# A change to a kernel

A Trainium2 kernel in Tile. Each change is traced through the code before it is run; then its result is given, and at the end why.

## The inputs

From the reference program:

~~~python
kernel_name = 'mk_pixart_seq_d4_seqx_r8_29a4b3'
~~~

The reference program's inputs, by name, type and shape:

~~~text
x: float32 [128, 64, 128]
ctx_1024: float32 [128, 64, 128]
cond_1024: float32 [128, 128]
L0_xcond_Wq: float32 [128, 128]
L0_xcond_bq: float32 [128]
L0_xcond_Wkv: float32 [128, 256]
L0_xcond_bkv: float32 [256]
L0_xcond_Wp: float32 [128, 128]
L0_xcond_bp: float32 [128]
L0_xcond_Wss_q: float32 [128, 256]
L0_xcond_bss_q: float32 [256]
L0_xcond_Wss_kv: float32 [128, 256]
L0_xcond_bss_kv: float32 [256]
L1_xcond_W_mod: float32 [128, 768]
L1_xcond_b_mod: float32 [768]
L1_xcond_W_qkv: float32 [128, 384]
L1_xcond_b_qkv: float32 [384]
L1_xcond_W_proj: float32 [128, 128]
L1_xcond_b_proj: float32 [128]
L1_xcond_W_qc: float32 [128, 128]
L1_xcond_b_qc: float32 [128]
L1_xcond_W_kvc: float32 [128, 256]
L1_xcond_b_kvc: float32 [256]
L1_xcond_W_cproj: float32 [128, 128]
L1_xcond_b_cproj: float32 [128]
L1_xcond_W_mlp1: float32 [128, 512]
L1_xcond_b_mlp1: float32 [512]
L1_xcond_W_mlp2: float32 [512, 128]
L1_xcond_b_mlp2: float32 [128]
L2_xcond_w_ada: float32 [128, 1152]
L2_xcond_b_ada: float32 [1152]
L2_xcond_w_qkv: float32 [128, 384]
L2_xcond_b_qkv: float32 [384]
L2_xcond_w_so: float32 [128, 128]
L2_xcond_b_so: float32 [128]
L2_xcond_w_q: float32 [128, 128]
L2_xcond_b_q: float32 [128]
L2_xcond_w_kv: float32 [128, 256]
L2_xcond_b_kv: float32 [256]
L2_xcond_w_co: float32 [128, 128]
L2_xcond_b_co: float32 [128]
L2_xcond_w_m1: float32 [128, 1024]
L2_xcond_b_m1: float32 [1024]
L2_xcond_w_m2: float32 [512, 128]
L2_xcond_b_m2: float32 [128]
L3_xcond_adaln_w: float32 [128, 768]
L3_xcond_adaln_b: float32 [768]
L3_xcond_qkv_w: float32 [128, 384]
L3_xcond_qkv_b: float32 [384]
L3_xcond_sa_proj_w: float32 [128, 128]
L3_xcond_sa_proj_b: float32 [128]
L3_xcond_q_w: float32 [128, 128]
L3_xcond_q_b: float32 [128]
L3_xcond_kv_w: float32 [128, 256]
L3_xcond_kv_b: float32 [256]
L3_xcond_ca_proj_w: float32 [128, 128]
L3_xcond_ca_proj_b: float32 [128]
L3_xcond_fc1_w: float32 [128, 512]
L3_xcond_fc1_b: float32 [512]
L3_xcond_fc2_w: float32 [512, 128]
L3_xcond_fc2_b: float32 [128]
~~~

## The kernel

This version passes the check below. Parts that the changes do not touch are left out, as marked.

~~~python
import math
import random
from contextlib import ExitStack
import concourse.bass as bass
import concourse.tile as tile
from concourse import mybir
from concourse.masks import make_identity
from concourse._compat import with_exitstack
F32 = mybir.dt.float32
AF = mybir.ActivationFunctionType
ALU = mybir.AluOpType
AX = mybir.AxisListType
P = 128
B, S, D = 128, 64, 128
NH, HD = 16, 8
NG = 4
CB = 8
T = CB * S
NCHUNK = B // CB
NT = T // P
NPAIR = CB // 2
N_ATTN = 7
TOPK = 16
MLP = 512
LANES = 8
NJ = MLP // P
TRIES = 48
NSOME = 30
NQBD, NPROB, NVAL = 3, 8, 4
SCALE = 1.0 / math.sqrt(HD)
REC_HI, REC_LO = 2.0**64, 2.0**-100
GONE = -(2.0**126)
BIASES = [
# ... lines 34 to 43 left out
NBIAS = sum(n for _, n in BIASES)
CONDS = [
# ... lines 46 to 51 left out
WEIGHTS = [
# ... lines 53 to 63 left out
MIXED = {
# ... lines 65 to 68 left out
PLAIN = [
# ... lines 70 to 73 left out
GATES = [
# ... lines 75 to 82 left out
PE, DVE, ACT, POOL, SP = "PE", "DVE", "ACT", "POOL", "SP"
class Planned:
    def __init__(self, make, kind, turn):
        self.make, self.kind, self.turn = make, kind, turn
        self.real, self.writer, self.readers, self.ops, self.end = None, None, [], [], 0.0
        self.taken = False
    def __call__(self):
        if self.real is None:
            self.real = self.make()
        return self.real
class Operation:
    def __init__(self, engine, cost, latency, tiles, needs, give, bulk, table, small, within):
        self.engine, self.cost, self.latency = engine, cost, latency
        self.tiles, self.needs, self.give, self.bulk = tiles, needs, give, bulk
        self.table, self.small, self.within = table, small, within
        self.end, self.after = None, []
        self.missing = sum(d.end is None for d in needs)
        self.ready = 0.0
        for d in needs:
            d.after.append(self)
            if d.end is not None:
                self.ready = max(self.ready, d.end + (Plan.HOP if d.engine != engine else 0.0))
class Plan:
    SPARE = 4
    HOP = 150.0
    SWITCH = 1300.0
    IDLE = 1000.0
    SHAPE = 95.0
    BLOCK = 256
    FETCH = 3400.0
    def __init__(self, tc, slots, warm, seed):
        self.tc, self.last, self.warm, self.random = tc, {}, warm, random.Random(seed)
        self.size = slots
        self.free = {kind: [(0.0, k) for k in range(n)] for kind, n in slots.items()}
        self.made, self.next_turn = {}, {}
        self.engine_free = dict.fromkeys((PE, DVE, ACT, POOL, SP), 0.0)
        self.ops = None
        self.table = None
        self.small, self.blocks = 0, [(k, -self.FETCH) for k in range(0, self.BLOCK, 32)]
    def tile(self, make, kind, bufs=None):
        if kind not in self.free:
            self.free[kind] = [(0.0, k) for k in range(bufs)]
        turn = None
        if bufs is not None:
            turn = self.made.get(kind, 0)
            self.made[kind] = turn + 1
        return Planned(make, kind, turn)
    def kept(self, real):
        t = Planned(None, None, None)
        t.real, t.taken = real, True
        return t
    def op(self, engine, cost, outs, ins, give, latency=0.0, bulk=False, table=None, small=0, within=False):
        tiles = list(dict.fromkeys([*outs, *ins]))
        needs = {}
        for t in tiles:
            if t.writer is not None:
                needs[t.writer] = True
        for t in outs:
            needs.update(dict.fromkeys(t.readers))
        o = Operation(engine, cost * self.random.uniform(0.99, 1.01), latency, tiles, needs, give, bulk, table, small, within)
        for t in outs:
            t.writer, t.readers = o, []
        for t in ins:
            if t not in outs:
                t.readers.append(o)
        for t in tiles:
            t.ops.append(o)
        self.ops.append(o)
    def start(self, o, first=True):
        at = self.engine_free[o.engine]
        if o.table not in (None, self.table):
            at += self.SWITCH
        if o.engine == PE and bool(o.small) != bool(self.small):
            at += self.SHAPE
        at = max(at, o.ready)
        want = {}
        for t in o.tiles:
            if not t.taken:
                want.setdefault(t.kind, []).append(t)
        o.want = want
        if want:
            if o.engine == PE:
                seen = {o}
                for t in o.tiles:
                    if t.kind in self.PSUM and not t.taken and not all(self.led(p, seen, want) for p in t.ops):
                        return None
            for kind, tiles in want.items():
                if len(self.free[kind]) < len(tiles) + (0 if first or kind != "some" else self.SPARE):
                    return None
                if tiles[0].turn is not None:
                    first = self.next_turn.get(kind, 0)
                    if sorted(t.turn for t in tiles) != list(range(first, first + len(tiles))):
                        return None
            for t in o.tiles:
                if not t.taken:
                    at = max(at, sorted(self.free[t.kind])[want[t.kind].index(t)][0])
        if o.small:
            at += self.late(o, at)
        return at
    def late(self, o, at, keep=False):
        total = 0.0
        for k, (used, asked) in enumerate(self.blocks):
            waits, n = 0.0, o.small
            while used + n >= self.BLOCK:
                n -= self.BLOCK - used
                there = at + waits + o.cost * (1 - n / o.small)
                waits += max(0.0, asked + self.FETCH - there)
                used, asked = 0, max(there, asked + self.FETCH)
            total += waits
            if keep:
                self.blocks[k] = used + n, asked
        return total / len(self.blocks)
    PSUM = ("mm", "ps", "po")
    def led(self, p, seen, want):
        if p.end is not None or p in seen:
            return True
        if not all(self.led(d, seen, want) for d in p.needs):
            return False
        seen.add(p)
        for t in p.tiles:
            if not t.taken and t not in want.setdefault(t.kind, []):
                want[t.kind].append(t)
        return True
    def give_out(self, o, at):
        idle, fresh = at - self.engine_free[o.engine], None
        for t in [t for tiles in o.want.values() for t in tiles]:
            if not t.taken:
                t.taken = True
                slots = self.free[t.kind]
                empty, t.slot = min(slots)
                slots.remove(min(slots))
                if o.engine == PE and t.kind in self.PSUM:
                    idle, fresh = min(idle, at - empty), fresh or t
                if t.turn is not None:
                    self.next_turn[t.kind] = t.turn + 1
                if self.tc is not None:
                    t()
        if self.tc is not None:
            if fresh and idle > self.IDLE:
                self.in_turn(lambda: self.warm(fresh(), idle / 2))
            self.in_turn(o.give)
        self.table = o.table or self.table
        if o.engine == PE:
            self.small = o.small
            if o.small:
                self.late(o, at, True)
        self.engine_free[o.engine] = at + o.cost
        o.end = at + o.cost + o.latency
        for d in o.after:
            d.missing -= 1
            d.ready = max(d.ready, o.end + (self.HOP if d.engine != o.engine else 0.0))
        for t in o.tiles:
            t.end = max(t.end, o.end)
            if t.kind is not None and all(p.end is not None for p in t.ops):
                self.free[t.kind].append((t.end + self.HOP, t.slot))
    def in_turn(self, give):
        traced = self.tc.nc.cur_bb.bb.instructions
        n = len(traced)
        give()
        behind = mybir.DependencyInfo(mybir.DependencyClass.NoSync, mybir.DependencyReason.DATA)
        for i in self.tc.nc.cur_bb.bb.instructions[n:]:
            if i.engine in self.last:
                self.tc.add_manual_dep(i, self.last[i.engine], behind, reason="in turn")
            self.last[i.engine] = i.name
    WINDOW, AHEAD = 80, 40
    def run(self, lanes, count, ahead=()):
        todo = [[] for _ in lanes] + [[(count, o) for o in ahead]]
        chunk = 0
        while True:
            for n, write in enumerate(lanes):
                if len(todo[n]) <= self.AHEAD and chunk < count:
                    self.ops = []
                    write(chunk)
                    todo[n] += [(chunk, o) for o in self.ops]
                    chunk += 1
            best = None
            oldest = min((ops[0][0] for ops in todo if ops), default=None)
            for n, ops in enumerate(todo):
                for i, (c, o) in enumerate(ops[: self.WINDOW]):
                    if o.missing or best and max(o.ready, self.engine_free[o.engine]) > best[0][0]:
                        continue
                    at = self.start(o, c == oldest or o.within)
                    if at is not None and (best is None or (at, o.bulk, i, c) < best[0]):
                        best = (at, o.bulk, i, c), n, i, o
            if best is None:
                return math.inf if any(todo) else max(self.engine_free.values())
            (at, *_), n, i, o = best
            del todo[n][i]
            self.give_out(o, at)
@with_exitstack
def kernel_body(ctx: ExitStack, tc: tile.TileContext, ins: dict, out: bass.AP, nchunk: int = NCHUNK):
    nc = tc.nc
    const = ctx.enter_context(tc.tile_pool(name="const", bufs=1))
    ps_mm = ctx.enter_context(tc.tile_pool(name="ps_mm", bufs=3, space=bass.MemoryType.PSUM))
    ps_s = ctx.enter_context(tc.tile_pool(name="ps_s", bufs=2, space=bass.MemoryType.PSUM))
    ps_o = ctx.enter_context(tc.tile_pool(name="ps_o", bufs=1, space=bass.MemoryType.PSUM))
    def mm_tile(name):
        return ps_mm.tile([P, T], F32, tag="mm", name=name)
    def mixed(to, of):
        nc.vector.tensor_copy(
            to.rearrange("p (g d h) -> p g h d", g=NG, h=4), of.rearrange("p (g h d) -> p g h d", g=NG, h=4)
        )
    ident = const.tile([P, P], F32, name="ident")
    make_identity(nc, ident)
    ones = const.tile([P, P], F32, name="ones")
    nc.gpsimd.memset(ones, 1.0)
    minus_half = const.tile([P, NT], F32, name="minus_half")
    nc.gpsimd.memset(minus_half, -0.5)
    cond_in = const.tile([P, D], F32, name="cond_in")
    bias_in = const.tile([NBIAS, P], F32, name="bias_in")
    bias = const.tile([P, NBIAS], F32, name="bias")
    mixed_bias = const.tile([P, NBIAS], F32, name="mixed_bias")
    bm1h = const.tile([P, NJ], F32, name="bm1h")
    scT = const.tile([P, B], F32, name="scT")
    dram = ctx.enter_context(tc.tile_pool(name="dram", bufs=1, space=bass.MemoryType.DRAM))
    gates_dram = [dram.tile([B, 2, D], F32, name=f"gates{n}") for n in range(len(GATES))]
    mods, W, plain, col, at = {}, {}, {}, {}, 0
    for name, n in BIASES:
        col[name] = at
        at += n
    for key, _, _, kinds in CONDS:
        for i, kind in enumerate(kinds.split()):
            if kind in ("scale", "shift"):
                mods[key, i] = const.tile([P, B], F32, name=f"mod_{key}_{i}")
    for name, k, n in WEIGHTS:
        W[name] = const.tile([P, n] if k == 1 else [P, k, n], F32, name=f"w_{name}")
    for name, *_ in PLAIN:
        plain[name] = const.tile([P, D], F32, name=f"plain_{name}")
    def bvec(name, i=0):
        return bias[:, col[name] + i : col[name] + i + 1]
    def bmix(name):
        return mixed_bias[:, col[name] : col[name] + 1]
    def prepare(plan, pool, ready):
        plan.ops = []
        op = plan.op
        start = plan.kept(True)
        def scratch(width):
            t = plan.tile(lambda: pool[t.slot][:, :width], "some")
            return t
        def mm(name):
            return plan.tile(lambda: mm_tile(name), "mm")
        ci, bi, th, mb, ph, biases = plan.kept(True), plan.kept(True), scratch(D), scratch(P), mm("ph"), plan.kept(True)
        op(SP, 500, [ci], [], lambda: nc.sync.dma_start(out=cond_in, in_=ins["cond_1024"]), 2000)
        op(SP, 500, [bi], [], lambda: nc.sync.dma_start(out=bias_in, in_=ins["biases"]), 2000)
        op(DVE, 290, [mb], [bi], lambda: mixed(mb()[:NBIAS], bias_in))
        def turn_biases():
            nc.tensor.transpose(ph()[:, :NBIAS], bias_in, ident[:NBIAS, :NBIAS])
            nc.tensor.transpose(ph()[:, P : P + NBIAS], mb()[:NBIAS], ident[:NBIAS, :NBIAS])
        def keep_biases():
            nc.vector.tensor_copy(bias, ph()[:, :NBIAS])
            nc.vector.tensor_copy(mixed_bias, ph()[:, P : P + NBIAS])
            at = col["L2_xcond_b_m1"]
            nc.vector.tensor_scalar(bm1h, bias[:, at : at + NJ], 0.5, None, ALU.mult)
        op(PE, 400, [ph], [bi, mb], turn_biases)
        op(DVE, 600, [biases], [ph], keep_biases)
        pc = mm("pc")
        op(ACT, 320, [th], [ci], lambda: nc.scalar.activation(th(), cond_in, AF.Tanh, scale=0.5))
        def silu():
            nc.vector.scalar_tensor_tensor(th(), th(), 1.0, cond_in, ALU.add, ALU.mult)
            nc.vector.tensor_scalar_mul(th(), th(), 0.5)
        op(DVE, 520, [th], [th, ci], silu)
        op(PE, 220, [pc], [th], lambda: nc.tensor.transpose(pc()[:, :P], th(), ident))
        sc = plan.kept(True)
        op(DVE, 290, [sc], [pc], lambda: nc.vector.tensor_copy(scT, pc()[:, :P]))
        def spread_bias(p, bname, i, start):
            r = col[bname] + i
            nc.tensor.matmul(p, lhsT=ident[:NBIAS, r : r + 1].to_broadcast([NBIAS, P]), rhs=bias_in, start=start, stop=True)
        def added(p, w, b, bv):
            if w is not None:
                nc.tensor.matmul(p, lhsT=bvec(*bv).to_broadcast([P, P]), rhs=W[w], start=True, stop=False)
            spread_bias(p, b, 0, w is None)
        for layer in range(4):
            of, late = f"L{layer}", layer > 1
            dma, queue = (nc.sync, SP) if late else (nc.scalar, ACT)
            parts, weights = [], {}
            for key, wname, bname, kinds in CONDS:
                if not key.startswith(of):
                    continue
                kinds = kinds.split()
                for i0 in range(0, len(kinds), 4):
                    some = kinds[i0 : i0 + 4]
                    cw, p = scratch(len(some) * P), mm("pm")
                    cols = slice(i0 * P, (i0 + len(some)) * P)
                    op(queue, 450, [cw], [], lambda cw=cw, wname=wname, cols=cols: dma.dma_start(
                        out=cw(), in_=ins[wname][:, cols]
                    ), 3500, bulk=late)
                    those = [(i, kind) for i, kind in enumerate(some) if kind in ("scale", "shift")]
                    def products(p=p, cw=cw, those=those):
                        for i, _ in those:
                            nc.tensor.matmul(
                                p()[:, i * P : (i + 1) * P], lhsT=cw()[:, i * P : (i + 1) * P], rhs=scT, start=True, stop=True
                            )
                    def keep(p=p, those=those, key=key, i0=i0, bname=bname):
                        for i, kind in those:
                            b, one = bvec(bname, i0 + i), (1.0, ALU.add) if kind == "scale" else (None,)
                            nc.vector.tensor_scalar(mods[key, i0 + i], p()[:, i * P : (i + 1) * P], b, one[0], ALU.add, *one[1:])
                    done = plan.kept(True)
                    if those:
                        op(PE, 223 * len(those), [p], [cw, sc], products, bulk=late)
                        op(DVE, 350 * len(those), [done], [p, biases], keep, bulk=late)
                        parts.append(done)
                    weights[key, i0] = cw
            ready_w = {}
            for name, k, n in WEIGHTS:
                if not name.startswith(of):
                    continue
                m = MIXED.get(name, 0)
                ready_w[name] = whole = plan.kept(True)
                if m:
                    raw = scratch(m)
                    op(queue, 450, [raw], [], lambda raw=raw, name=name, m=m: dma.dma_start(
                        out=raw(), in_=ins[name][:, :m]
                    ), 3000, bulk=late)
                    def order(raw=raw, name=name, m=m):
                        for i in range(0, m, P):
                            mixed(W[name][:, i : i + P], raw()[:, i : i + P])
                    part = plan.kept(True)
                    op(DVE, 280 * m // P, [part], [raw], order, bulk=late)
                    parts.append(part)
                if m < n:
                    of_w, to = (ins[name][:, m:], W[name][:, m:]) if k == 1 else (
                        ins[name].rearrange("(k p) n -> p k n", p=P), W[name]
                    )
                    op(queue, 450, [whole], [], lambda of_w=of_w, to=to: dma.dma_start(out=to, in_=of_w), 3000, bulk=late)
                    parts.append(whole)
            for name, w, b, bv in PLAIN:
                if name.startswith(of):
                    p, done = mm("pb"), plan.kept(True)
                    op(PE, 450, [p], [ready_w[w], bi, biases], lambda p=p, w=w, b=b, bv=bv: added(p()[:, :D], w, b, bv), bulk=late)
                    op(ACT, 300, [done], [p], lambda p=p, name=name: nc.scalar.copy(plain[name], p()[:, :D]), bulk=late)
                    parts.append(done)
            for n, (key, i, w, b, bv) in enumerate(GATES):
                if key != of:
                    continue
                bname, kinds = next((bname, kinds.split()) for k, _, bname, kinds in CONDS if k == key)
                cw, g, p, done = weights[key, i - i % 4], scratch(2 * D), mm("pg"), plan.kept(True)
                def products(cw=cw, i=i, p=p, bname=bname, w=w, b=b, bv=bv):
                    nc.tensor.matmul(
                        p()[:, :D], lhsT=scT, rhs=cw()[:, i % 4 * P : (i % 4 + 1) * P], start=True, stop=False
                    )
                    spread_bias(p()[:, :D], bname, i, False)
                    added(p()[:, D : 2 * D], w, b, bv and bv)
                def keep(g=g, p=p, half=kinds[i] == "half"):
                    nc.vector.tensor_copy(g()[:, :D], p()[:, :D])
                    nc.vector.tensor_tensor(g()[:, D:], g()[:, :D], p()[:, D : 2 * D], ALU.mult)
                    if half:
                        nc.vector.tensor_scalar_mul(g()[:, :D], g()[:, :D], 0.5)
                op(PE, 900, [p], [cw, sc, bi, biases, *([ready_w[w]] if w else [])], products, bulk=late)
                op(DVE, 600, [g], [p], keep, bulk=late)
                op(SP, 400, [done], [g], lambda n=n, g=g: nc.sync.dma_start(
                    out=gates_dram[n].rearrange("b k d -> b (k d)"), in_=g()
                ), 2500, bulk=late)
                parts.append(done)
            op(SP, 1, [ready[layer]], parts, lambda: None)
        return plan.ops
    x_flat = ins["x"].rearrange("b s d -> (b s) d")
    c_flat = ins["ctx_1024"].rearrange("b s d -> (b s) d")
    o_flat = out.rearrange("b s d -> (b s) d")
    def by_batch(m, c):
        return m[:, c * CB : (c + 1) * CB].unsqueeze(2).to_broadcast([P, CB, S])
    def b3(t):
        return t.rearrange("p (b s) -> p b s", b=CB)
    HW = HD + 1
    def lane(n, plan, work, safe, acc, ready, vblocks, queries, pool):
        op, layer = plan.op, [0]
        def wop(engine, cost, outs, takes, *rest, **how):
            op(engine, cost, outs, [*takes, ready[layer[0]]], *rest, **how)
        def sb(shape, tag, bufs=1):
            name = f"{tag}{n}"
            return plan.tile(lambda: work.tile(shape, F32, tag=name, name=name, bufs=bufs), name, bufs)
        def mm(name):
            return plan.tile(lambda: mm_tile(name), "mm")
        def shared(shape, tag):
            return plan.tile(lambda: work.tile(shape, F32, tag=tag, name=tag, bufs=plan.size[tag]), tag)
        def some(shape):
            def make():
                a = pool[t.slot]
                return a.rearrange("p (a b) -> p a b", a=shape[1]) if len(shape) == 3 else (
                    a.rearrange("p (a b c) -> p a b c", a=shape[1], b=shape[2]) if len(shape) == 4 else a
                )
            t = plan.tile(make, "some")
            return t
        if not safe:
            sums = [plan.kept(a) for a in acc]
        def load(src, c, tag=None, behind=()):
            t = sb([P, NT, D], "x") if tag == "x" else some([P, NT, D])
            op(SP, 100, [t], behind, lambda: nc.sync.dma_start(
                out=t(), in_=src[c * T : (c + 1) * T, :].rearrange("(t p) d -> p t d", p=P)
            ), 4000)
            return t
        def flip(x, name):
            p = mm(name)
            def turn():
                for t in range(NT):
                    nc.tensor.transpose(p()[:, t * P : (t + 1) * P], x()[:, t, :], ident)
            op(PE, 460, [p], [x], turn)
            return p
        def moments(x):
            parts = sb([P, NT, 3], "parts")
            def stats():
                for t in range(0, NT, 2):
                    nc.vector.bn_stats(
                        parts()[:, t : t + 2, :].rearrange("p t k -> p (t k)"),
                        x()[:, t : t + 2, :].rearrange("p t d -> p d t"),
                    )
            op(DVE, 740, [parts], [x], stats)
            return parts
        def normal(x, mv, eps):
            rstd = sb([P, NT], "rstd", 2)
            op(DVE, 238, [rstd], [mv], lambda: nc.vector.tensor_scalar(
                rstd().unsqueeze(2), mv()[:, :, 2:3], 1.0 / D, eps, ALU.mult, ALU.add
            ))
            op(POOL, 1070, [rstd], [rstd], lambda: nc.gpsimd.tensor_tensor(rstd(), rstd(), minus_half, ALU.pow))
            xn = some([P, NT, D])
            def norm():
                for t in range(NT):
                    nc.vector.tensor_scalar(
                        xn()[:, t, :], x()[:, t, :], mv()[:, t, 1:2], rstd()[:, t : t + 1], ALU.subtract, ALU.mult
                    )
            op(DVE, 1480, [xn], [x, mv, rstd], norm)
            return flip(xn, "pn")
        def modulate(h, pn, scale, shift, c):
            wop(DVE, 690, [h], [pn], lambda: nc.vector.tensor_tensor(b3(h()), b3(pn()), by_batch(scale, c), ALU.mult))
            op(POOL, 1080, [h], [h], lambda: nc.gpsimd.tensor_tensor(b3(h()), b3(h()), by_batch(shift, c), ALU.add))
        def ln(x, eps, scale=None, shift=None, c=None):
            mv = moments(x)
            pn = normal(x, mv, eps)
            h = some([P, T])
            if scale is None:
                op(ACT, 585, [h], [pn], lambda: nc.scalar.copy(h(), pn()))
            else:
                modulate(h, pn, scale, shift, c)
            return h, mv
        def attention(hq, hkv, wq, bq, wk, wv, topk=False):
            taken = plan.kept(True)
            pk = mm("pk")
            wop(PE, 865, [pk], [hkv], lambda: nc.tensor.matmul(pk(), lhsT=wk, rhs=hkv(), start=True, stop=True))
            kT = some([P, T])
            op(ACT, 585, [kT], [pk], lambda: nc.scalar.copy(kT(), pk()))
            pq, qbd = mm("pq"), plan.tile(lambda: queries[qbd.slot], "qbd")
            wop(PE, 865, [pq, qbd, taken], [hq], lambda: nc.tensor.matmul(pq(), lhsT=wq, rhs=hq(), start=True, stop=True))
            qT = some([P, T])
            op(ACT, 590, [qT, qbd], [pq], lambda: nc.scalar.activation(qT(), pq(), AF.Identity, bias=bq))
            def spread():
                for j in range(4):
                    nc.sync.dma_start(out=qbd()[j::4, j, :], in_=qT()[j::4, :])
            op(SP, 2900, [qbd], [qT], spread, 2500)
            pv = mm("pv")
            vbuf = plan.tile(lambda: vblocks[vbuf.slot], "values")
            def values():
                for m in range(NPAIR):
                    cols = slice(m * P, (m + 1) * P)
                    nc.tensor.matmul(pv()[:, cols], lhsT=hkv()[:, cols], rhs=wv, start=True, stop=True)
            wop(PE, 900, [pv, vbuf], [hkv, taken], values)
            def keep():
                for b in range(2):
                    rows = slice(b * S, (b + 1) * S)
                    nc.scalar.copy(
                        vbuf()[rows, :, :, b, 0:HD],
                        pv()[rows].rearrange("p (m h d) -> p m h d", m=NPAIR, d=HD),
                    )
            op(ACT, 1200, [vbuf], [pv], keep)
            on = some([P, 2, 2, D])
            recs = sb([P, 2, NH, 2], "rec", 2)
            if topk and not safe:
                counts = sb([P, 8], "counts")
            def probs():
                return [shared([P, 2, 2, 4, S], "prob") for _ in range(2)]
            def weigh(quad):
                pscs = [plan.tile(lambda: ps_s.tile([P, 2, 2, 4 * S], F32, tag="ps", name="ps"), "ps") for _ in range(2)]
                def scores():
                    for u in range(2):
                        for b in range(2):
                            for g in range(NG):
                                bb = quad * 4 + u * 2 + b
                                rows, cols = slice(32 * g, 32 * g + 32), slice(bb * S, (bb + 1) * S)
                                nc.tensor.matmul(
                                    pscs[g // 2]()[b * S : (b + 1) * S, g % 2, u].rearrange("p (h q) -> p h q", h=4),
                                    lhsT=kT()[rows, cols],
                                    rhs=qbd()[rows, :, cols],
                                    start=True,
                                    stop=True,
                                )
                prs = probs()
                op(PE, 1050, [*pscs, *prs, taken], [kT, qbd], scores, small=64)
                for psc, pr in zip(pscs, prs):
                    op(ACT, 1020, [pr], [psc], lambda pr=pr, psc=psc: nc.scalar.activation(
# ... lines 570 to 573 left out
            def weigh_rows(i, prs):
                quad, gp = divmod(i, 2)
                psc = plan.tile(lambda: ps_s.tile([P, 2, 2, 2, 2, S], F32, tag="ps", name="ps"), "ps")
                def scores():
                    for u in range(2):
                        for k in range(2):
                            for b in range(2):
                                for e in range(2):
                                    for gi in range(2):
                                        g, bb = 2 * gp + gi, quad * 4 + u * 2 + b
                                        rows, cols = slice(32 * g, 32 * g + 32), slice(bb * S, (bb + 1) * S)
                                        nc.tensor.matmul(
                                            psc()[e * S : (e + 1) * S, gi, u, k, b],
                                            lhsT=qbd()[rows, 2 * k + e, cols],
                                            rhs=kT()[rows, cols],
                                            start=True,
                                            stop=True,
                                        )
                pr = prs[gp]
                op(PE, 1088, [psc] if gp else [psc, *prs, taken], [kT, qbd], scores, small=128, within=gp > 0)
                exs = []
                for half in range(2):
                    ex = some([P, 8, S])
                    def s8(half=half):
                        return psc().rearrange("p g u k b s -> p (g u k b) s")[:, 8 * half : 8 * half + 8]
# ... lines 599 to 613 left out
                            def take(ex=ex, w=w, m1=m1, m2=m2, j0=j0):
                                rows = range(j0, j0 + 2)
                                for j in rows:
                                    nc.vector.max(m1()[:, j, :], ex()[:, j, :])
                                for j in rows:
                                    nc.vector.match_replace(w()[:, j, :], m1()[:, j, :], ex()[:, j, :], GONE)
                                for j in rows:
                                    nc.vector.max(m2()[:, j, :], w()[:, j, :])
                                for j in rows if safe else ():
                                    nc.vector.match_replace(w()[:, j, :], m2()[:, j, :], w()[:, j, :], GONE)
# ... lines 624 to 650 left out
                    def turn(ppt=ppt, ex=ex):
                        for k in range(4):
                            nc.tensor.transpose(
                                ppt()[:, k * P : (k + 1) * P],
                                ex()[:, 2 * k : 2 * k + 2, :].rearrange("p b s -> p (b s)"), ident,
                            )
                    op(PE, 460, [ppt], [ex], turn)
                    def back(ppt=ppt, half=half):
                        pr8 = pr().rearrange("p g u (k e) q -> p (g u k) (e q)", e=2)
                        nc.scalar.copy(pr8[:, 4 * half : 4 * half + 4], ppt().rearrange("p (k q) -> p k q", k=4))
                    op(ACT, 600, [pr], [ppt], back)
            def gather(quad, prs):
                po = plan.tile(lambda: ps_o.tile([P, NH, 2, HW], F32, tag="po", name="po"), "po")
# ... lines 664 to 696 left out
                def watch():
                    r = recs().rearrange("p v h b -> p (v h b)")
                    nc.gpsimd.tensor_scalar(fits, r, REC_LO, None, ALU.is_ge)
                    nc.gpsimd.tensor_tensor(acc[0], acc[0], r, ALU.add)
                    nc.gpsimd.tensor_tensor(acc[1], acc[1], fits, ALU.add)
# ... lines 702 to 707 left out
            def turn():
                pot5 = pot().rearrange("p (v u b q) -> p v b u q", v=2, u=2, b=2)
                for quad in range(2):
                    for b in range(2):
                        nc.tensor.transpose(pot5[:, quad, b], on()[:, quad, b, :], ident)
# ... lines 713 to 715 left out
            return oT
        def by_token(n, part, c, behind):
            g = some([P, NT, D])
            def fetch():
                for e in range(2):
                    rows = gates_dram[n][c * CB + e : (c + 1) * CB : 2, part, :]
                    nc.sync.dma_start(
                        out=g()[e * S : (e + 1) * S], in_=rows.unsqueeze(0).to_broadcast([S, NT, D])
                    )
            wop(SP, 1300, [g], behind, fetch, 2500)
            return g
        def add(x, gate, c, parts):
            if isinstance(gate, str):
                wop(POOL, 1310, [x], [x], lambda: nc.gpsimd.tensor_tensor(
                    x(), x(), plain[gate].unsqueeze(1).to_broadcast([P, NT, D]), ALU.add
                ), bulk=True)
            else:
                g = by_token(gate, 1, c, [parts])
                op(POOL, 1310, [x], [x, g], lambda: nc.gpsimd.tensor_tensor(x(), x(), g(), ALU.add), bulk=True)
        def residual(py, x, gate, c, behind):
            if isinstance(gate, str):
                op(DVE, 690, [x], [x, py], lambda: nc.vector.tensor_tensor(x(), v3(py()), x(), ALU.add))
            else:
                g = by_token(gate, 0, c, [behind])
                y = some([P, NT, D])
                op(DVE, 690, [y], [py, g], lambda: nc.vector.tensor_tensor(y(), v3(py()), g(), ALU.mult))
                op(POOL, 1310, [x], [x, y], lambda: nc.gpsimd.tensor_tensor(x(), x(), y(), ALU.add))
        def v3(p):
            return p.rearrange("p (t d) -> p t d", t=NT)
        def project(oT, w, x, gate, c):
            py = mm("py")
            def product():
                for t in range(NT):
                    cols = slice(t * P, (t + 1) * P)
                    nc.tensor.matmul(py()[:, cols], lhsT=oT()[:, cols], rhs=w, start=True, stop=True)
            wop(PE, 900, [py], [oT], product)
            residual(py, x, gate, c, oT.behind)
        def mlp_out(gs, w2, x, gate, c):
            py = mm("py")
            def sum_up():
                for t in range(NT):
                    cols = slice(t * P, (t + 1) * P)
                    for j in range(NJ):
                        nc.tensor.matmul(
                            py()[:, cols], lhsT=gs[j // 2]()[:, j % 2, cols], rhs=w2[:, j, :], start=(j == 0), stop=(j == NJ - 1)
                        )
            wop(PE, 3570, [py], gs, sum_up)
            residual(py, x, gate, c, gs[1])
        def product(w, j, h, name, *takes):
            p = mm(name)
            wop(PE, 865, [p, *takes], [h], lambda: nc.tensor.matmul(
                p(), lhsT=w[:, j * P : (j + 1) * P], rhs=h(), start=True, stop=True
            ))
            return p
        def gelu_mlp(h, w1, b1, w2, x, gate, c):
            gs = [shared([P, NJ // 2, T], "prob") for _ in range(2)]
            def part(j):
                ph = product(w1, j, h, "ph", *([] if j else gs))
                op(ACT, 690, [gs[j // 2]], [ph], lambda: nc.scalar.activation(
                    gs[j // 2]()[:, j % 2, :], ph(), AF.Gelu_apprx_tanh, bias=bvec(b1, j)
                ), table="gelu")
            for j in range(NJ):
                part(j)
            mlp_out(gs, w2, x, gate, c)
        def swiglu_mlp(h, w1, b1, w2, x, gate, c):
            gs = [shared([P, NJ // 2, T], "prob") for _ in range(2)]
            def part(j):
                pa = product(w1, j, h, "pa", *([] if j else gs))
                z, w = some([P, T]), some([P, T])
                op(ACT, 690, [z], [pa], lambda: nc.scalar.activation(z(), pa(), AF.Identity, bias=bvec(b1, j)))
                op(ACT, 690, [w], [pa], lambda: nc.scalar.activation(
                    w(), pa(), AF.Tanh, bias=bm1h[:, j : j + 1], scale=0.5
                ))
                op(DVE, 740, [z], [w, z], lambda: nc.vector.scalar_tensor_tensor(z(), w(), 1.0, z(), ALU.add, ALU.mult))
                pg = product(w1, NJ + j, h, "pg")
                op(DVE, 740, [gs[j // 2]], [pg, z], lambda: nc.vector.scalar_tensor_tensor(
                    gs[j // 2]()[:, j % 2, :], pg(), bvec(b1, NJ + j), z(), ALU.add, ALU.mult
                ))
# ... lines 794 to 796 left out
        def chunk(c):
            def qkv(w, b):
                w = W[w]
                return w[:, 0:D], bmix(b), w[:, D : 2 * D], w[:, 2 * D : 3 * D]
            def q_kv(wq, bq, wkv):
                w = W[wkv]
                return W[wq], bmix(bq), w[:, 0:D], w[:, D : 2 * D]
            x = load(x_flat, c, "x")
            def scaled(key, scale, shift):
                return mods[key, scale], mods[key, shift], c
            def context(behind, eps=None, *scaled):
                ct, ck = load(c_flat, c, behind=behind), some([P, T])
                pn = flip(ct, "pc") if eps is None else normal(ct, moments(ct), eps)
                if scaled:
                    modulate(ck, pn, *scaled)
                else:
                    op(ACT, 585, [ck], [pn], lambda: nc.scalar.copy(ck(), pn()))
                return ck
            layer[0] = 0
            ck = context((), 1e-5, *scaled("L0kv", 0, 1))
            h, mv = ln(x, 1e-5, *scaled("L0q", 0, 1))
            add(x, "L0", c, mv)
            o = attention(h, ck, *q_kv("L0_xcond_Wq", "L0_xcond_bq", "L0_xcond_Wkv"))
            project(o, W["L0_xcond_Wp"], x, "L0", c)
            layer[0] = 1
            h, mv = ln(x, 1e-6, *scaled("L1", 1, 0))
            add(x, 0, c, mv)
            o = attention(h, h, *qkv("L1_xcond_W_qkv", "L1_xcond_b_qkv"))
            project(o, W["L1_xcond_W_proj"], x, 0, c)
            ck = context([o.behind], 1e-6)
            h, mv = ln(x, 1e-6)
            add(x, "L1c", c, mv)
# ... lines 829 to 831 left out
            add(x, 1, c, mv)
            gelu_mlp(h, W["L1_xcond_W_mlp1"], "L1_xcond_b_mlp1", W["L1_xcond_W_mlp2"], x, 1, c)
            layer[0] = 2
            h, mv = ln(x, 1e-6, *scaled("L2", 1, 0))
            add(x, 2, c, mv)
            o = attention(h, h, *qkv("L2_xcond_w_qkv", "L2_xcond_b_qkv"))
            project(o, W["L2_xcond_w_so"], x, 2, c)
            ck = context([o.behind])
            h, mv = ln(x, 1e-6, *scaled("L2", 4, 3))
            add(x, 3, c, mv)
# ... lines 842 to 847 left out
            swiglu_mlp(h, W["L2_xcond_w_m1"], "L2_xcond_b_m1", W["L2_xcond_w_m2"], x, 4, c)
            layer[0] = 3
            h, mv = ln(x, 1e-6, *scaled("L3", 1, 0))
            add(x, 5, c, mv)
            o = attention(h, h, *qkv("L3_xcond_qkv_w", "L3_xcond_qkv_b"))
            project(o, W["L3_xcond_sa_proj_w"], x, 5, c)
            ck = context([o.behind])
            h, mv = ln(x, 1e-6)
            add(x, "L3c", c, mv)
            o = attention(h, ck, *q_kv("L3_xcond_q_w", "L3_xcond_q_b", "L3_xcond_kv_w"))
            project(o, W["L3_xcond_ca_proj_w"], x, "L3c", c)
            h, mv = ln(x, 1e-6, *scaled("L3", 4, 3))
            add(x, 6, c, mv)
            gelu_mlp(h, W["L3_xcond_fc1_w"], "L3_xcond_fc1_b", W["L3_xcond_fc2_w"], x, 6, c)
            op(SP, 100, [], [x], lambda: nc.sync.dma_start(
                out=o_flat[c * T : (c + 1) * T, :].rearrange("(t p) d -> p t d", p=P), in_=x()
            ), 4000)
        return chunk
    def network(lanes, safe, acc=None):
        def warm(tile, ns):
            axes = " ".join("abcde"[: len(tile.shape) - 1])
            flat = tile.rearrange(f"p {axes} -> p ({axes})")
            columns = int(ns / 1.7)
            while columns > 0:
                n = min(columns, flat.shape[1], 512)
                nc.tensor.matmul(flat[:, :n], lhsT=ident, rhs=W["L1_xcond_W_mlp1"][:, :n], start=True, stop=True)
                columns -= n
        slots = {"mm": 3, "ps": 2, "po": 1, "qbd": 1 if safe else NQBD, "prob": 2 if safe else NPROB,
                 "values": 1 if safe else NVAL, "some": 10 if safe else NSOME}
        def planned(seed, tc=None, work=None, *tiles):
            plan = Plan(tc, slots, warm, seed)
            tiles, ready = tiles or (None, None, None), [plan.kept(True) for _ in range(4)]
            ahead = () if safe else prepare(plan, tiles[-1], ready)
            plan.engine_free[POOL] = 0.0 if safe else 10000.0
            return plan.run([lane(n, plan, work, safe, acc, ready, *tiles) for n in range(min(lanes, nchunk))], nchunk, ahead)
        seed = 0 if safe else min(range(TRIES), key=planned)
        with tc.tile_pool(name=f"work{int(safe)}", bufs=1) as work:
            vblocks = []
            for k in range(slots["values"]):
                v = work.tile([P, NPAIR, NH, 2, HW], F32, tag=f"vbuf{k}", name=f"vbuf{k}", bufs=1)
                nc.gpsimd.memset(v, 0.0)
                for b in range(2):
                    nc.gpsimd.memset(v[b * S : (b + 1) * S, :, :, b, HD : HD + 1], 1.0)
                vblocks.append(v)
            queries = []
            for k in range(slots["qbd"]):
                q = work.tile([P, 4, T], F32, tag=f"qbd{k}", name=f"qbd{k}", bufs=1)
                nc.gpsimd.memset(q, 0.0)
                queries.append(q)
            pool = [work.tile([P, T], F32, tag=f"some{k}", name=f"some{k}", bufs=1) for k in range(slots["some"])]
            assert planned(seed, tc, work, vblocks, queries, pool) < math.inf
    acc = [const.tile([P, m], F32, name=k) for k, m in (("recsum", 4 * NH), ("fitting", 4 * NH), ("taken", 8))]
    fits = const.tile([P, 4 * NH], F32, name="fits")
    for a in acc:
        nc.gpsimd.memset(a, 0.0)
    network(LANES, False, acc)
    ok = const.tile([P, 8 * NH + 8], F32, name="ok")
    nc.vector.tensor_scalar(ok[:, 0 : 4 * NH], acc[0], REC_HI, None, ALU.is_le)
    nc.vector.tensor_scalar(ok[:, 4 * NH : 8 * NH], acc[1], float(N_ATTN * nchunk), None, ALU.is_equal)
    nc.vector.tensor_scalar(ok[:, 8 * NH :], acc[2], float(8 * TOPK * nchunk), None, ALU.is_equal)
    ok1 = const.tile([P, 1], F32, name="ok1")
    nc.vector.tensor_reduce(ok1, ok, AX.X, ALU.min)
    pok = mm_tile("pok")
    nc.tensor.matmul(pok[0:1, 0:1], lhsT=ok1, rhs=ones[:, 0:1], start=True, stop=True)
    n_ok = const.tile([1, 1], mybir.dt.int32, name="n_ok")
    nc.vector.tensor_copy(n_ok, pok[0:1, 0:1])
# ... lines 914 to 916 left out
def kernel(**inputs):
# ... lines 918 to 927 left out
    for name, a in host.items():
        a = _np.ascontiguousarray(a)
        arrays[f"in_{name}_dram"] = a
        args[name] = nc.dram_tensor(
            f"in_{name}_dram", a.shape, _mybir.dt.from_np(a.dtype), kind="ExternalInput"
        ).ap()
    out = nc.dram_tensor("out_0_dram", (B, S, D), F32, kind="ExternalOutput").ap()
# ... lines 935 to 939 left out
~~~

## The check

Each version is built for the chip and then run in the instruction-level simulator with its race detector on. The run must end, and the outputs must be finite and agree with the reference within bounds. A version can fail by a data race, a semaphore race, a deadlock, NaN or inf, wrong values, a read of memory that it has not written, or a refusal by the build. The simulator fills memory that was never written with NaN and refuses most reads of bytes that still belong to an earlier tile. Tile gives a tile its slot at its first write; tiles of one tag take their slots in the order in which the code first writes them, while other ready work may be reordered; a deadlock over slots is found when the kernel is built.

## Change 1, to the kernel above

~~~diff
--- before.py
+++ after.py
@@ -246,7 +246,7 @@
             self.last[i.engine] = i.name
     WINDOW, AHEAD = 80, 40
     def run(self, lanes, count, ahead=()):
-        todo = [[] for _ in lanes] + [[(count, o) for o in ahead]]
+        todo = [[] for _ in lanes] + [[(-1, o) for o in ahead]]
         chunk = 0
         while True:
             for n, write in enumerate(lanes):
@@ -256,14 +256,14 @@
                     todo[n] += [(chunk, o) for o in self.ops]
                     chunk += 1
             best = None
-            oldest = min((ops[0][0] for ops in todo if ops), default=None)
+            oldest = min((ops[0][0] for ops in todo[: len(lanes)] if ops), default=None)
             for n, ops in enumerate(todo):
                 for i, (c, o) in enumerate(ops[: self.WINDOW]):
                     if o.missing or best and max(o.ready, self.engine_free[o.engine]) > best[0][0]:
                         continue
                     at = self.start(o, c == oldest or o.within)
-                    if at is not None and (best is None or (at, o.bulk, i, c) < best[0]):
-                        best = (at, o.bulk, i, c), n, i, o
+                    if at is not None and (best is None or (at, o.bulk, c >= 0, i, c) < best[0]):
+                        best = (at, o.bulk, c >= 0, i, c), n, i, o
             if best is None:
                 return math.inf if any(todo) else max(self.engine_free.values())
             (at, *_), n, i, o = best
@@ -312,10 +312,22 @@
         return bias[:, col[name] + i : col[name] + i + 1]
     def bmix(name):
         return mixed_bias[:, col[name] : col[name] + 1]
-    def prepare(plan, pool, ready):
+    def prepare(plan, ready, all_of_it, vblocks, queries, pool):
         plan.ops = []
         op = plan.op
-        start = plan.kept(True)
+        def clear(kind, cost, give):
+            t = plan.tile(lambda: None, kind)
+            op(POOL, cost, [t], [], lambda: give(t.slot))
+            return t
+        def clear_values(k):
+            nc.gpsimd.memset(vblocks[k], 0.0)
+            for b in range(2):
+                nc.gpsimd.memset(vblocks[k][b * S : (b + 1) * S, :, :, b, HD : HD + 1], 1.0)
+        cleared = [clear("qbd", 1800, lambda k: nc.gpsimd.memset(queries[k], 0.0)) for _ in range(plan.size["qbd"])]
+        cleared += [clear("values", 1500, clear_values) for _ in range(plan.size["values"])]
+        if not all_of_it:
+            op(SP, 1, ready, cleared, lambda: None)
+            return plan.ops
         def scratch(width):
             t = plan.tile(lambda: pool[t.slot][:, :width], "some")
             return t
@@ -354,7 +366,7 @@
         for layer in range(4):
             of, late = f"L{layer}", layer > 1
             dma, queue = (nc.sync, SP) if late else (nc.scalar, ACT)
-            parts, weights = [], {}
+            parts, weights, behind = cleared if layer == 0 else [], {}, [ready[layer - 2]] if late else []
             for key, wname, bname, kinds in CONDS:
                 if not key.startswith(of):
                     continue
@@ -363,7 +375,7 @@
                     some = kinds[i0 : i0 + 4]
                     cw, p = scratch(len(some) * P), mm("pm")
                     cols = slice(i0 * P, (i0 + len(some)) * P)
-                    op(queue, 450, [cw], [], lambda cw=cw, wname=wname, cols=cols: dma.dma_start(
+                    op(queue, 450, [cw], behind, lambda cw=cw, wname=wname, cols=cols: dma.dma_start(
                         out=cw(), in_=ins[wname][:, cols]
                     ), 3500, bulk=late)
                     those = [(i, kind) for i, kind in enumerate(some) if kind in ("scale", "shift")]
@@ -390,7 +402,7 @@
                 ready_w[name] = whole = plan.kept(True)
                 if m:
                     raw = scratch(m)
-                    op(queue, 450, [raw], [], lambda raw=raw, name=name, m=m: dma.dma_start(
+                    op(queue, 450, [raw], behind, lambda raw=raw, name=name, m=m: dma.dma_start(
                         out=raw(), in_=ins[name][:, :m]
                     ), 3000, bulk=late)
                     def order(raw=raw, name=name, m=m):
@@ -403,7 +415,7 @@
                     of_w, to = (ins[name][:, m:], W[name][:, m:]) if k == 1 else (
                         ins[name].rearrange("(k p) n -> p k n", p=P), W[name]
                     )
-                    op(queue, 450, [whole], [], lambda of_w=of_w, to=to: dma.dma_start(out=to, in_=of_w), 3000, bulk=late)
+                    op(queue, 450, [whole], behind, lambda of_w=of_w, to=to: dma.dma_start(out=to, in_=of_w), 3000, bulk=late)
                     parts.append(whole)
             for name, w, b, bv in PLAIN:
                 if name.startswith(of):
@@ -421,7 +433,7 @@
                         p()[:, :D], lhsT=scT, rhs=cw()[:, i % 4 * P : (i % 4 + 1) * P], start=True, stop=False
                     )
                     spread_bias(p()[:, :D], bname, i, False)
-                    added(p()[:, D : 2 * D], w, b, bv and bv)
+                    added(p()[:, D : 2 * D], w, b, bv)
                 def keep(g=g, p=p, half=kinds[i] == "half"):
                     nc.vector.tensor_copy(g()[:, :D], p()[:, :D])
                     nc.vector.tensor_tensor(g()[:, D:], g()[:, :D], p()[:, D : 2 * D], ALU.mult)
@@ -466,7 +478,7 @@
             sums = [plan.kept(a) for a in acc]
         def load(src, c, tag=None, behind=()):
             t = sb([P, NT, D], "x") if tag == "x" else some([P, NT, D])
-            op(SP, 100, [t], behind, lambda: nc.sync.dma_start(
+            op(SP, 900, [t], behind, lambda: nc.sync.dma_start(
                 out=t(), in_=src[c * T : (c + 1) * T, :].rearrange("(t p) d -> p t d", p=P)
             ), 4000)
             return t
@@ -870,29 +882,24 @@
             columns = int(ns / 1.7)
             while columns > 0:
                 n = min(columns, flat.shape[1], 512)
-                nc.tensor.matmul(flat[:, :n], lhsT=ident, rhs=W["L1_xcond_W_mlp1"][:, :n], start=True, stop=True)
+                nc.tensor.matmul(flat[:, :n], lhsT=ident, rhs=ident[:, 0:1].to_broadcast([P, n]), start=True, stop=True)
                 columns -= n
         slots = {"mm": 3, "ps": 2, "po": 1, "qbd": 1 if safe else NQBD, "prob": 2 if safe else NPROB,
                  "values": 1 if safe else NVAL, "some": 10 if safe else NSOME}
         def planned(seed, tc=None, work=None, *tiles):
             plan = Plan(tc, slots, warm, seed)
             tiles, ready = tiles or (None, None, None), [plan.kept(True) for _ in range(4)]
-            ahead = () if safe else prepare(plan, tiles[-1], ready)
-            plan.engine_free[POOL] = 0.0 if safe else 10000.0
+            ahead = prepare(plan, ready, not safe, *tiles)
             return plan.run([lane(n, plan, work, safe, acc, ready, *tiles) for n in range(min(lanes, nchunk))], nchunk, ahead)
         seed = 0 if safe else min(range(TRIES), key=planned)
         with tc.tile_pool(name=f"work{int(safe)}", bufs=1) as work:
             vblocks = []
             for k in range(slots["values"]):
                 v = work.tile([P, NPAIR, NH, 2, HW], F32, tag=f"vbuf{k}", name=f"vbuf{k}", bufs=1)
-                nc.gpsimd.memset(v, 0.0)
-                for b in range(2):
-                    nc.gpsimd.memset(v[b * S : (b + 1) * S, :, :, b, HD : HD + 1], 1.0)
                 vblocks.append(v)
             queries = []
             for k in range(slots["qbd"]):
                 q = work.tile([P, 4, T], F32, tag=f"qbd{k}", name=f"qbd{k}", bufs=1)
-                nc.gpsimd.memset(q, 0.0)
                 queries.append(q)
             pool = [work.tile([P, T], F32, tag=f"some{k}", name=f"some{k}", bufs=1) for k in range(slots["some"])]
             assert planned(seed, tc, work, vblocks, queries, pool) < math.inf
~~~

### Trace

1. The hunks in order, without judgement.
   - `Plan.run`: prepare ops carry chunk number -1 instead of `count`; `oldest` looks only at the lanes' lists; the choice key gains `c >= 0`.
   - `prepare`: new signature; `clear` ops on POOL for kinds "qbd" and "values"; early return when not `all_of_it`; `start = plan.kept(True)` goes.
   - Per layer: `parts` starts as `cleared` for layer 0; `behind` holds `ready[layer - 2]` for layers 2 and 3, as an input of three DMA ops.
   - `bv and bv` becomes `bv`; the cost of `load` goes from 100 to 900.
   - `warm`: `rhs` becomes a broadcast column of `ident`.
   - `planned`: prepare always called; the POOL delay goes; the eager memsets of `vblocks` and `queries` go.

2. Arguments. The call is `prepare(plan, ready, not safe, *tiles)`, and the emission call is `planned(seed, tc, work, vblocks, queries, pool)`, so `tiles` is (vblocks, queries, pool). This matches `def prepare(plan, ready, all_of_it, vblocks, queries, pool)`. In a trial plan `tiles` is three Nones. Are they indexed? `clear_values` and the lambdas run only in `give_out`, guarded by `if self.tc is not None`. They are not touched.

3. Does every buffer get cleared exactly once? `clear` calls `plan.tile(lambda: None, kind)` and names `t.slot` in its give. The count is `plan.size["qbd"]` = 3 and `plan.size["values"]` = 4, with 1 and 1 in the safe network. Two clears would share a slot only if the first clear's slot returned before the second took one. A slot returns when `all(p.end is not None for p in t.ops)`. Each clear tile is also an input of the op that writes `ready[0]`, since `cleared` is in `parts` (or directly in the safe op). That op needs all clears to end. So three clears hold slots 0, 1, 2 together, and four hold 0 to 3. `t` is local to each call of `clear`, so the lambdas do not share it.

4. `t()` in `give_out` calls `make`, which returns None; `real` stays None and nothing reads it. `turn` is None because `bufs` is None, and both kinds are in `slots`, so `self.free` has them.

5. Can an attention touch `queries[k]` or `vblocks[k]` before its memset is traced? The first taker of qbd is `wop(PE, 865, [pq, qbd, taken], [hq], ...)`, and of values `wop(PE, 900, [pv, vbuf], ...)`. `wop` adds `ready[layer[0]]` to the inputs. At layer 0 its writer is the SP op over all clears. The partial writers, `spread` and `keep`, come later through qbd and vbuf. The memsets are therefore earlier in the traced program, and Tile makes the waits from the traced accesses. The model op's give, `lambda: None`, adds no instruction, and none is needed. The zeros and the 1.0 column at `HD : HD + 1` of a vblock stay, since `keep` writes only `[rows, :, :, b, 0:HD]`.

6. Is `ready` defined when lanes read it? The full path ends each layer with `op(SP, 1, [ready[layer]], parts, ...)`. The safe path writes all four at once with `op(SP, 1, ready, cleared, lambda: None)`. `ahead = prepare(...)` runs before the lanes write ops in `run`, so each `writer` is set. `behind` for layer 2 names `ready[0]`, whose op already exists; layer 3 names `ready[1]`. No cycle follows: layers depend only on lower ones.

7. Precedence in `parts, weights, behind = cleared if layer == 0 else [], {}, [ready[layer - 2]] if late else []`. A conditional binds tighter than the comma, so three values result: at layer 0 `cleared, {}, []`; at layer 2 `[], {}, [ready[0]]`. `parts` aliases `cleared` at layer 0; appending harms nothing, as `cleared` is not read again.

8. Planning stall: `c == oldest` is never true for c = -1, so prepare must leave SPARE = 4 of 30 "some" slots. The older code gave it `count`, equal to `oldest` only once the lanes emptied. Can the lanes starve it? Before `ready[0]`, a lane holds at most three at once of `ct`, a context `xn`, an x `xn`, `ck` and `h`. For 8 lanes that is 24, leaving 6, which meets 1 + 4; once `norm` ends, `ct` is free, leaving 14. Layers 2 and 3 now wait for `ready[0]` and `ready[1]`, so their scratches cannot crowd out layers 0 and 1.

9. Can lanes take the three "mm" slots with `pn` while prepare needs "mm"? `start` on PE calls `led` on every op of the PSUM tile. For `pn` that reaches `modulate`, then the `ready[0]` writer, then every unfinished prepare op, adding their mm tiles to `want`. More than three gives None. So lanes wait until prepare's need fits. The clears add at most 3 qbd and 4 values tiles to that `want`, which equals the sizes of those lists. If `give_out` takes a clear's tile early this way, it still gets its own slot.

10. WINDOW = 80: the clears are first in the ahead list, and finished ops are deleted, so layers 0 and 1 come before the blocked late DMAs. A seed that stalls returns `math.inf`, and `min` over 48 picks a finite one where any exists. The safe run has seed 0, one slot of each kind, and two clears plus one SP op; these have no inputs beyond themselves.

11. Key change: `(at, o.bulk, c >= 0, i, c)` is built the same way on both sides, and `(at, *_), n, i, o = best` still unpacks. `oldest` with empty lanes gives None, and `c == None` is False.

12. `warm`: who writes `ident`? `make_identity(nc, ident)` comes before any network, so the bytes are finite. `ident[:, 0:1].to_broadcast([P, n])` is [128, n] in SBUF with a zero step on the free dim and dim 0 stepping a row, as the Trainium skill's SBUF page asks of an operand. n stays at most 512, one bank. The matmul writes the tile just taken, with `start=True`, before the op's own matmuls on PE. The op's own matmuls, with `start=True` on each column's first write, overwrite it wherever they write, and the skill's PSUM page says PE writes land in issue order. The former read of a weight that arrives by DMA is gone.

13. Does anything else use the removed `start`? Inside `prepare`, `spread_bias` has its own parameter and the other uses are keywords. `bv and bv` equals `bv`, and `added` unpacks it only when `w` is not None.

14. POOL neighbours: the memsets now sit among `pow` and `add` ops through `in_turn`, which adds only same-engine order edges in traced order. The two memsets over one vblock are consecutive writes of the same bytes by partition, and Tile tracks them. Both operands are SBUF, which GpSimd may write. With `engine_free[POOL]` at 0 the clears model about 11.4 µs, an estimate.

15. Space: no tile is added; the tags `vbuf{k}` and `qbd{k}` keep bufs=1. They get their first write during emission instead of before it, each with its own tag, so no other tile competes for them.

16. Lines left out in `chunk`, `gather`, `weigh`, `weigh_rows`, `normal`, `swiglu_mlp` and `kernel` are not changed and are not relied on. The riskiest new access is the clearing of `vblocks` and `queries` from inside the plan, closed by `op(SP, 1, [ready[layer]], parts, lambda: None)` with `cleared` in `parts`. The remaining doubt is a planning stall in every trial, which step 9 makes unlikely. The forecast is a pass.

Verdict before the run: it passes the check (chance of passing: 88 in 100).

### Result

The version passed the check. It also gave the right result on a Trainium2 chip.

## Why change 1 passed

A near version read memory that it had not written, or went out of bounds:

~~~text
RuntimeError: Attempt to read data for sbuf tensor w_L1_xcond_W_mlp1_117 (id: 41) accessed memory that's uninitialized
~~~

From that version to this one:

~~~diff
--- before.py
+++ after.py
@@ -883,5 +883,5 @@
             while columns > 0:
                 n = min(columns, flat.shape[1], 512)
-                nc.tensor.matmul(flat[:, :n], lhsT=ident, rhs=W["L1_xcond_W_mlp1"][:, :n], start=True, stop=True)
+                nc.tensor.matmul(flat[:, :n], lhsT=ident, rhs=ident[:, 0:1].to_broadcast([P, n]), start=True, stop=True)
                 columns -= n
         slots = {"mm": 3, "ps": 2, "po": 1, "qbd": 1 if safe else NQBD, "prob": 2 if safe else NPROB,
~~~

The easiest place to break was `warm`, which `give_out` runs as one or more extra matmuls before `o.give` when a PE op takes a PSUM tile and both PE and that tile's slot have idled more than `IDLE`. It is not an op, so `needs` and `ready` carry nothing for the operands that it reads. To be safe in every schedule, they must be written before the first warm matmul can be traced; a write before the plan starts ensures that. This rule follows from the code.

`rhs=ident[:, 0:1].to_broadcast([P, n])` meets it, because `make_identity(nc, ident)` is traced before any network. The near version differs only there: it reads `W["L1_xcond_W_mlp1"][:, :n]`, which a layer-1 DMA in `prepare` fills. The message names that tensor as uninitialized, so a warm matmul was traced before the DMA; which warm matmul is not printed.

The original kernel has the same read and passed. No edge of the plan protected it, only the chosen schedule. There, lane loads win ties on SP against `cond_in` and `bias_in`, likely delaying the first PE op while ACT issues more weight DMAs. With `c >= 0` in the key, preparation goes first. The first PE op then models near 3590 (1000 + 2000 + 150 + 290 + 150), when ACT can have started at most about eight DMAs at 450 each. `WEIGHTS` is left out, so this part is likely, not run.

The clears are safe because `cleared` feeds `ready[0]`.

The trace in hindsight. The forecast was right. Step 12 decided it, naming the removed weight read and the early writer of `ident`; steps 3 and 5 closed the clears.

False words:
- Step 8, "cannot crowd out layers 0 and 1": layer 2 waits only for `ready[0]`, so its scratches can compete with unfinished layer 1.
- Step 9, "then every unfinished prepare op": `led` follows `needs`, so it reaches what `ready[0]` needs, not all layers.
- Step 14, "The two memsets over one vblock": there are three, one of zeros and one of 1.0 for each of two `b`.
- Step 10, "one slot of each kind": among the kinds in `slots`, that holds for the cleared kinds and `po` only; the safe network has 3 "mm", 2 "ps", 2 "prob" and 10 "some" slots.
- Step 16, "Lines left out in `chunk`, `gather`, `weigh`, `weigh_rows`, `normal`": `normal` is printed whole.

The sums 24, 6, 14 and 11.4 µs recount correctly. The result settles step 16's doubt: at least one of the trial seeds gave a finite plan, and the emission assert held. No step rested on left-out lines.

To carry over. When a change reorders or hastens scheduled work, check each instruction emitted outside the planner's dependency graph, such as a warm-up matmul: every operand that such a matmul reads must be written before the earliest point at which it can be traced, not merely early in the old schedule.
